# A change to a kernel

A Trainium2 kernel in raw Bass. Each change is traced through the code before it is run; then its result is given, and at the end why.

## The inputs

From the reference program:

~~~python
kernel_name = 'mk_conv_attn_hybrid_d4_conv_nchw512_r4_bdd4ac'
~~~

The reference program's inputs, by name, type and shape:

~~~text
x: float32 [2, 128, 16, 16]
L0_conv_wq: float32 [16, 128]
L0_conv_bq: float32 [16]
L0_conv_wk: float32 [16, 128]
L0_conv_bk: float32 [16]
L0_conv_wv: float32 [128, 128]
L0_conv_bv: float32 [128]
L0_conv_gamma_pos: float32 [1]
L0_conv_gamma_chan: float32 [1]
L0_conv_alpha: float32 [1]
L0_conv_beta: float32 [1]
L1_conv_weight: float32 [128, 128, 3, 3]
L1_conv_bias: float32 [128]
L1_conv_mask_weight: float32 [128]
L1_conv_filter: float32 [128, 1]
L2_attn_W_Q: float32 [128, 128]
L2_attn_b_Q: float32 [128]
L2_attn_W_K: float32 [128, 128]
L2_attn_b_K: float32 [128]
L2_attn_W_V: float32 [128, 128]
L2_attn_b_V: float32 [128]
L2_attn_W_O: float32 [128, 128]
L2_attn_b_O: float32 [128]
L2_ffn_Wr: float32 [8, 128]
L2_ffn_br: float32 [8]
L2_ffn_W1: float32 [8, 128, 256]
L2_ffn_b1: float32 [8, 256]
L2_ffn_W2: float32 [8, 256, 128]
L2_ffn_b2: float32 [8, 128]
L3_attn_l_in_w: float32 [384, 128]
L3_attn_l_in_b: float32 [384]
L3_attn_l_out_w: float32 [128, 128]
L3_attn_l_out_b: float32 [128]
L3_attn_g_in_w: float32 [384, 128]
L3_attn_g_in_b: float32 [384]
L3_attn_g_out_w: float32 [128, 128]
L3_attn_g_out_b: float32 [128]
L3_attn_ffn_w1: float32 [512, 128]
L3_attn_ffn_b1: float32 [512]
L3_attn_ffn_w2: float32 [128, 512]
L3_attn_ffn_b2: float32 [128]
L3_attn_ln1_g: float32 [128]
L3_attn_ln1_b: float32 [128]
L3_attn_ln2_g: float32 [128]
L3_attn_ln2_b: float32 [128]
L3_ffn_gate_w: float32 [128, 16]
L3_ffn_routing_bias: float32 [16]
L3_ffn_w1: float32 [16, 128, 1365]
L3_ffn_w2: float32 [16, 128, 1365]
L3_ffn_w3: float32 [16, 1365, 128]
L3_ffn_sw1: float32 [128, 1365]
L3_ffn_sw2: float32 [128, 1365]
L3_ffn_sw3: float32 [1365, 128]
~~~

## The kernel

This version passes the check below. Parts that the changes do not touch are left out, as marked.

~~~python
from contextlib import ExitStack
import concourse.bass as bass
from concourse import mybir
F32 = mybir.dt.float32
BF16 = mybir.dt.bfloat16
F32R = mybir.dt.float32r
ALU = mybir.AluOpType
ACT = mybir.ActivationFunctionType
AX = mybir.AxisListType
C = 128
B = 2
SIDE = 16
PIX = SIDE * SIDE
N = B * PIX
NT = N // 128
# ... lines 16 to 21 left out
E3, K3, H3 = 16, 4, 1365
HT = -(-H3 // 128)
H_LAST = H3 - (HT - 1) * 128
H_PAD = HT * 128
SLOTS = 128
# ... lines 27 to 30 left out
MIN_PAIRS = 7
MAX_PAIRS = 20
NI = MAX_PAIRS + 2
STEPS3 = 2 * NI
ROW_ID, ROW_WEIGHT, ROW_EXPERT, ROW_W = C, C + 1, C + 1 + K3, C + 1 + 2 * K3
GROUPS = [(0, 4), (4, 8), (8, HT)]
# ... lines 37 to 84 left out
    before = [ROWS4 * v + q + 1 for v in range(u) for q in range(ROWS4) if UNIT_BANKS[v][q] == UNIT_BANKS[u][r]]
# ... lines 86 to 88 left out
def build(nc, x_in, conv_w, taps_w, att_w, experts2_w, b2_w, l3_w, rows_w, sw1_in, sw2_in, sw3_in, w1_in, w2_in, w3_in, sorted_rows, out):
    with ExitStack() as ctx:
        sems = {}
        def sem(name):
            if name not in sems:
                sems[name] = ctx.enter_context(nc.semaphore(name))
            return sems[name]
# ... lines 96 to 155 left out
        blank = sb("blank", [128, ROW_W])
# ... lines 157 to 197 left out
        token_rows = sb("token_rows", [128, NT, ROW_W])
# ... lines 199 to 256 left out
        e3 = sb("e3", [128, NT, K3])
        s3 = sb("s3", [128, NT])
        lgm3 = sb("lgm3", [128, NT, K3])
        best = sb("best", [128, NT, 8])
        best_at = sb("best_at", [128, NT, 8], mybir.dt.uint32)
        best_no = token_rows[:, :, ROW_EXPERT:ROW_EXPERT + K3]
        same = room("mixture", [128, NT, K3, E3])
        chosen = sb("chosen", [128, NT, E3])
        chosen_bf = sb("chosen_bf", [128, NT, E3], BF16)
        place = sb("place", [128, NT, K3])
        place_of = sb("place_of", [128, NT, E3])
        pick = sb("pick", [128, 2, NT, SLOTS])
        place_blocks = sb("place_blocks", [128, NT, K3])
        run_base = sb("run_base", [128, NS, RUN])
        in_run = room("mixture", [128, NT * K3, NS * RUN])
        chosen_no = sb("chosen_no", [128, NT * K3])
        row_base = sb("row_base", [128, NT * K3])
        row_no = sb("row_no", [128, NT * K3], mybir.dt.int32)
        halves = sb("halves", [128, E3])
        keys3 = sb("keys3", [128, E3])
        keys_left = sb("keys_left", [128, E3])
        ranked = sb("ranked", [128, E3])
        placed = room("mixture", [128, E3, E3])
        run_key = sb("run_key", [128, NS * RUN])
        run_halves = sb("run_halves", [128, NS, RUN])
        run_expert = sb("run_expert", [128, NS, RUN])
        run_next = sb("run_next", [128, NS, RUN - 1])
        run_end = sb("run_end", [128, NS, RUN])
        reach = room("mixture", [128, NS, NI, RUN - 1])
        moved = room("mixture", [128, NS, NI, RUN - 1])
        past = room("mixture", [128, NS, NI])
        longest = sb("longest", [128, 2])
        plan = sb("plan", [128, 2, 2, NI, 2])
        plan_int = sb("plan_int", [1, 2, 2, NI, 2], mybir.dt.int32)
        pairs = sb("pairs", [128, 2])
        pairs_int = sb("pairs_int", [1, 2], mybir.dt.int32)
        w1 = [[sb(f"w1_0{x}", [128, H_PAD]) for x in range(2)], [late("late", [128, H_PAD]) for x in range(2)]]
        w2 = [[sb(f"w2_0{x}", [128, H_PAD]) for x in range(2)], [late("late", [128, H_PAD]) for x in range(2)]]
        w3 = [[sb(f"w3_0{x}", [128, HT, C]) for x in range(2)], [late("late", [128, HT, C]) for x in range(2)]]
        silu = room("mixture", [128, 2, 512])
        hs = room("mixture", [128, 3, N])
        he = room("mixture", [128, 2, HT, SLOTS])
        xe = room("mixture", [128, 2, SLOTS])
        outT = room("mixture", [128, B, PIX])
        slot_rows = sb("slot_rows", [128, 2, ROW_W])
        slot_blocks = sb("slot_blocks", [128, 2, C])
        spread = sb("spread", [128, 2, N], F32R)
        ye_hi = sb("ye_hi", [128, 2, C], F32R)
        ye_lo = sb("ye_lo", [128, 2, C], F32R)
        slot_weight = sb("slot_weight", [128, 2])
        slot_weights = sb("slot_weights", [128, K3])
        slot_expert = sb("slot_expert", [128, NI * 2])
        block = ctx.enter_context(nc.Block())
        @block.sync
        def _(sp):
            sp.dma_start(x0[:], x_in.rearrange("b c n -> c b n")).then_inc(sem("x_in"), 16)
            sp.dma_start(rows[:], rows_w.partition_broadcast(128)).then_inc(sem("rows_in"), 16)
            sp.dma_start(taps[:], taps_w).then_inc(sem("taps_in"), 16)
            sp.dma_start(att[:], att_w).then_inc(sem("att_in"), 16)
            sp.dma_start(b2[:], b2_w).then_inc(sem("b2_in"), 16)
            sp.dma_start(l3[:], l3_w).then_inc(sem("l3_in"), 16)
            for p in range(STEPS2):
                sp.dma_start(ew2[p][:], experts2_w[p, :, :]).then_inc(sem(f"ew2_in{p}"), 16)
            sp.wait_ge(sem("masks_made"), 1)
            sp.dma_start(sorted_rows.rearrange("k p w -> p k w"), blank[:].unsqueeze(1).broadcast_to([128, STEPS3, ROW_W]))\
                .then_inc(sem("rows_blank"), 16)
            for e in range(STEPS2, E2):
                p = e % STEPS2
                sp.wait_ge(sem("expert2_mm"), CREDIT + e - STEPS2 + 1)
                sp.dma_start(ew2[p][:], experts2_w[e, :, :]).then_inc(sem(f"ew2_in{p}"), 16)
            def load_up(p, x, a1, a2):
                sp.dma_start(w1[p][x][:, 0:H3], a1).then_inc(sem(f"up_in{p}{x}"), 16)
                sp.dma_start(w2[p][x][:, 0:H3], a2).then_inc(sem(f"up_in{p}{x}"), 16)
            def load_down(p, x, a3):
                sp.dma_start(w3[p][x][:, :, :].rearrange("p t d -> p (t d)"), a3).then_inc(sem(f"down_in{p}{x}"), 16)
            load_up(0, 0, sw1_in, sw2_in)
            load_down(0, 0, sw3_in)
            def up_weights(e):
                return (w1_in[bass.ds(e, 1), :, :].rearrange("e c h -> c (e h)"),
                        w2_in[bass.ds(e, 1), :, :].rearrange("e c h -> c (e h)"))
            def down_weights(e):
                return w3_in[bass.ds(e, 1), :, :].rearrange("e p h -> p (e h)")
            def expert(k, x):
                return sp.value_load(plan_int[0:1, 0, x, :, :].rearrange("a i l -> a (i l)")[:, bass.ds(k, 1)],
                                     min_val=0, max_val=E3 - 1)
            def is_other(k, x):
                return sp.value_load(plan_int[0:1, 1, x, :, :].rearrange("a i l -> a (i l)")[:, bass.ds(k, 1)],
                                     min_val=0, max_val=1)
            sp.wait_ge(sem("plan_ready"), 1)
            first = [expert(0, x) for x in range(2)]
            for x in range(2):
                load_up(1, x, *up_weights(first[x]))
            for x in range(2):
                load_down(1, x, down_weights(first[x]))
            second = [expert(1, x) for x in range(2)]
            load_up(0, 1, *up_weights(second[1]))
            load_down(0, 1, down_weights(second[1]))
            sp.wait_ge(sem("sb_mm"), HT)
# ... lines 355 to 376 stand in the diff
                    with sp.If(other[x] < 1):
                        sp.sem_inc(sem(f"up_in{p}{x}"), 32)
                sp.wait_ge(sem("down_mm"), k + 1)
                sp.sem_inc(sem("down_seen"), 1)
                for x in range(2):
                    with sp.If(other[x] > 0):
                        load_down(p, x, down_weights(e[x]))
                    with sp.If(other[x] < 1):
                        sp.sem_inc(sem(f"down_in{p}{x}"), 16)
            sp.wait_ge(sem("pairs_ready"), 1)
            n_pairs = sp.value_load(pairs_int[0:1, 0:1], min_val=MIN_PAIRS, max_val=MAX_PAIRS)
            with sp.Fori(1, n_pairs) as i:
                load_step(1, 2 * i)
                load_step(0, 2 * i + 1)
# ... lines 391 to 398 stand in the diff
        @block.gpsimd
        def _(pool):
            def select(out, pattern, base, mult, op, fill):
                return nc.gpsimd.affine_select(out=out, in_=out, compare_op=op, fill=fill, base=base, pattern=pattern,
                                               channel_multiplier=mult)
            made = [0]
            def make(ins):
                made[0] += 1
                ins.then_inc(sem("pool_step"), 1)
                pool.wait_ge(sem("pool_step"), made[0])
            nc.gpsimd.memset(ones_bf[:], 1.0).then_inc(sem("ones_bf_made"), 1)
            make(nc.gpsimd.memset(ident[:], 0.0))
            make(select(ident[:], [[-1, 128]], 0, 1, ALU.not_equal, 1.0))
            make(nc.gpsimd.memset(eps[:], EPS))
            nc.gpsimd.memset(ones[:], 1.0).then_inc(sem("ident_made"), 1)
            nc.gpsimd.memset(pad[:], 0.0).then_inc(sem("pad_made"), 1)
            g = group_mean[:].rearrange("p (g c) -> p g c", c=GROUP)
            make(nc.gpsimd.memset(group_mean[:], 1.0 / GROUP))
            make(select(g, [[-GROUP, C // GROUP], [0, GROUP]], 0, 1, ALU.is_ge, 0.0))
            make(select(g, [[GROUP, C // GROUP], [0, GROUP]], GROUP - 1, -1, ALU.is_ge, 0.0))
            nc.gpsimd.iota(ramp[:], pattern=[[1, SIDE]], base=1, channel_multiplier=0,
                           allow_small_or_imprecise_dtypes=True).then_inc(sem("group_made"), 1)
            g = head_block[:].rearrange("p (g c) -> p g c", c=HD)
            make(nc.gpsimd.memset(head_block[:], 1.0))
            make(select(g, [[-HD, HEADS], [0, HD]], 0, 1, ALU.is_ge, 0.0))
            make(select(g, [[HD, HEADS], [0, HD]], HD - 1, -1, ALU.is_ge, 0.0))
            make(nc.gpsimd.memset(head_mask[:], 1.0))
            make(select(head_mask[:], [[-HD, HEADS]], 0, 1, ALU.is_ge, 0.0))
            make(select(head_mask[:], [[HD, HEADS]], HD - 1, -1, ALU.is_ge, 0.0))
            make(nc.gpsimd.memset(tile_mask[:], 1.0))
            make(select(tile_mask[:], [[-32, ROWS4]], 0, 1, ALU.is_ge, 0.0))
            make(select(tile_mask[:], [[32, ROWS4]], 31, -1, ALU.is_ge, 0.0))
            make(nc.gpsimd.memset(q_edge[:], 0.0))
            make(nc.gpsimd.memset(before2[:], 1.0))
            make(select(before2[:], [[1, E2], [-1, E2]], -1, 0, ALU.is_ge, 0.0))
            make(nc.gpsimd.memset(den_row[:], 0.0))
            make(select(den_row[:], [[-32, 4]], -HD, 1, ALU.not_equal, 1.0))
            make(nc.gpsimd.memset(band[:], 0.0))
            make(select(band[:], [[-1, 128]], WINDOW, 1, ALU.is_ge, MASKED))
            make(select(band[:], [[1, 128]], WINDOW, -1, ALU.is_ge, MASKED))
            make(nc.gpsimd.memset(edge_band[:], 0.0))
            make(select(edge_band[:], [[HEADS, EDGE_K]], HEADS - 1, -1, ALU.is_ge, MASKED))
            make(select(edge_band[:], [[-HEADS, EDGE_K]], 2 * WINDOW * HEADS, 1, ALU.is_ge, MASKED))
            make(nc.gpsimd.tensor_copy(ident_bf[:], ident[:]))
            make(nc.gpsimd.memset(earlier_bf[:], 1.0))
            make(select(earlier_bf[:], [[1, 128]], -1, -1, ALU.is_ge, 0.0))
            make(nc.gpsimd.iota(slot_no[:], pattern=[[1, (BLOCKS + 1) * HALF]], base=0, channel_multiplier=0,
                                allow_small_or_imprecise_dtypes=True))
            make(nc.gpsimd.iota(minus_expert[:], pattern=[[-1, E3]], base=0, channel_multiplier=0,
                                allow_small_or_imprecise_dtypes=True))
            make(nc.gpsimd.memset(blank[:], 0.0))
            make(nc.gpsimd.iota(token_rows[:, :, ROW_ID:ROW_ID + 1], pattern=[[128, NT], [0, 1]], base=1,
                                channel_multiplier=1, allow_small_or_imprecise_dtypes=True))
            make(nc.gpsimd.iota(stream_at[:], pattern=[[HALF, 2], [SLOTS, 2], [0, RUN]], base=0, channel_multiplier=0,
                                allow_small_or_imprecise_dtypes=True))
            make(nc.gpsimd.memset(order[:], 0.0))
            for (x, l), ranks in STREAMS.items():
                for j, r in enumerate(ranks):
                    to = (2 * x + l) * RUN + j
                    make(nc.gpsimd.memset(order[:, to, r:r + 1], 1.0))
            pool.sem_inc(sem("masks_made"), 1)
            pool.wait_ge(sem("pad_ready"), B)
            for x in range(2):
                make(nc.gpsimd.memset(w1[0][x][:, H3:H_PAD], 0.0))
                make(nc.gpsimd.memset(w2[0][x][:, H3:H_PAD], 0.0))
            make(nc.gpsimd.memset(nmax3[:], 0.0))
            make(nc.gpsimd.memset(vg[:], 0.0))
            make(nc.gpsimd.memset(vl[:], 0.0))
            make(nc.gpsimd.memset(vg[:, :, :, HD:HD + 1], 1.0))
            make(nc.gpsimd.memset(vl[:, :, :, HD:HD + 1], 1.0))
            pool.sem_inc(sem("values_made"), 1)
            pool.wait_ge(sem("plan_ready"), 1)
            for x in range(2):
                make(nc.gpsimd.memset(w1[1][x][:, H3:H_PAD], 0.0))
                make(nc.gpsimd.memset(w2[1][x][:, H3:H_PAD], 0.0))
            pool.sem_inc(sem("values_made"), 1)
            pool.wait_ge(sem("rows_blank"), 16)
            pool.wait_ge(sem("row_no_ready"), 1)
            every_row = sorted_rows.rearrange("k p w -> (k p) w")
            for t in range(NT):
                for c in range(K3):
                    at = t * K3 + c
                    nc.gpsimd.indirect_dma_start(every_row, bass.IndirectOffsetOnAxis(ap=row_no[:, at:at + 1], axis=0),
                                                 token_rows[:, t, :], None).then_inc(sem("rows_sorted"), 16)
        @block.tensor
        def _(pe):
# ... lines 485 to 490 left out
            pe.sem_inc(sem("expert2_mm"), CREDIT)
            pe.sem_inc(sem("down_mm"), 1)
            pe.sem_inc(sem("scatter_mm"), 1)
            pe.sem_inc(sem("b3_mm"), len(GROUPS))
# ... lines 495 to 906 left out
            def shared_up(t):
# ... lines 908 to 913 left out
                mm(bank[2 + t % 2][:, :], w2[0][0][:, 128 * t:128 * t + 128], yt[:], start=True, stop=True)\
                    .then_inc(sem("sb_mm"), 1)
            def shared_down(t):
                m = 128 if t < HT - 1 else H_LAST
# ... lines 918 to 934 left out
            def gather_first(k):
                pe.wait_ge(sem("pick_ready"), 2 * k + 2)
                for t in range(NT):
                    last = mm(bank[5 + k][:, 0:ROW_W], pick[:, k, t, :], token_rows[:, t, :], start=(t == 0),
                              stop=(t == NT - 1))
                last.then_inc(sem("first_rows_mm"), 1)
            def turn_rows(p):
                tr(bank[4 if p else 6][:, 0:SLOTS], slot_rows[:, p, 0:C], ident[:]).then_inc(sem("xe_mm"), 1)
# ... lines 943 to 945 left out
            for t in range(HT):
# ... lines 947 to 949 left out
                if t == HT - 1:
# ... lines 951 to 956 left out
            for p in range(2):
                pe.sem_inc(sem(f"rows_in{p}"), 16 * (C // 32 + 1))
            for p in range(2):
                turn_rows(1 - p)
            shared_down(HT - 1).then_inc(sem("down_mm"), 1)
            def compute(p, k, uses, last_step=False):
# ... lines 963 to 966 left out
                for g, (t0, t1) in enumerate(GROUPS):
                    slot = (3 * (1 - p) + g) % 2
                    pe.wait_ge(sem("he_ready"), 3 * k + g + 1)
                    for w, b, name in ((w1, slot, "a3_mm"), (w2, 2 + slot, "b3_mm")):
# ... lines 971 to 980 left out
                pe.wait_ge(sem("spread_ready"), k + 1)
# ... lines 982 to 984 left out
                for t in range(HT):
# ... lines 986 to 988 left out
                    m = 128 if t < HT - 1 else H_LAST
                    for x in range(2):
                        r = HALF * x
                        last = mm(bank[5][r:r + HALF, 0:C], he[0:m, p, t, r:r + HALF], w3[p][x][0:m, t, :],
                                  start=(t == 0), stop=(t == HT - 1), tile_position=(0, r))
                last.then_inc(sem("down_mm"), 1)
            n_pairs = pe.value_load(pairs_int[0:1, 0:1], min_val=MIN_PAIRS, max_val=MAX_PAIRS)
            with pe.Fori(0, n_pairs) as i:
                compute(1, 2 * i, i + 1)
                compute(0, 2 * i + 1, i + 1)
            single = pe.value_load(pairs_int[0:1, 1:2], min_val=0, max_val=1)
            with pe.If(single > 0):
                compute(1, 2 * n_pairs, n_pairs + 1, last_step=True)
                pe.wait_ge(sem("ye_ready"), 2 * n_pairs + 2)
                scatter(1).then_inc(sem("out_mm"), 1)
            with pe.If(single < 1):
                pe.wait_ge(sem("ye_ready"), 2 * n_pairs + 1)
                scatter(0).then_inc(sem("out_mm"), 1)
        @block.scalar
        def _(act):
# ... lines 1009 to 1012 left out
            act.sem_inc(sem("h2_ready"), 2 * CREDIT)
# ... lines 1014 to 1048 left out
                    act.wait_ge(sem("yT_mm"), NT * turn_of(k) + 2 * half + 2)
                    copy(yT[k][:, PIX * half:PIX * half + PIX], bank[b + half][:, 0:PIX])\
                        .then_inc(sem("yT_ready"), 1)
            deviation(LN_ATT2)
            ln_copy(LN_ATT2, 4)
            for b in range(B):
                last = copy(t2[:, 2 * b:2 * b + 2, :].rearrange("p t c -> p (t c)"), bank[7 if b else 3][:, 0:PIX])
            last.then_inc(sem("t2_ready"), 1)
            prepare(ACT.Exp)
            for b in range(B):
                act.wait_ge(sem("knmax_ready"), 1)
                nc.scalar.activation(ek[:, b, :], bank[0][:, PIX * b:PIX * b + PIX], ACT.Exp, bias=knmax[:, b:b + 1],
                                     accum_out=sek[:, b:b + 1]).then_inc(sem("ek_ready"), 1)
            act.wait_ge(sem("ekT_mm"), 1)
            copy(ekT[:].rearrange("p t c -> p (t c)"), bank[3][:, :]).then_inc(sem("ekT_ready"), 1)
            act.wait_ge(sem("att2_ready"), 1)
            nc.scalar.activation(eq[:].rearrange("p t c -> p (t c)"), qs[:].rearrange("p g c -> p (g c)"), ACT.Exp)\
                .then_inc(sem("eq_ready"), 1)
            act.wait_ge(sem("eqT_mm"), 1)
            copy(eqT[:], bank[3][:, :]).then_inc(sem("eqT_ready"), 1)
            act.wait_ge(sem("attended2_mm"), 2)
            copy(num2[:], bank[6][:, :]).then_inc(sem("num2_ready"), 1)
            deviation(LN_FFN2)
            ln_copy(LN_FFN2, 4)
            act.wait_ge(sem("logits_ready"), 1)
            nc.scalar.activation(e2[:], lg2[:], ACT.Exp).then_inc(sem("exps_ready"), 1)
            prepare(ACT.Gelu)
            with act.Fori(0, E2 // STEPS2) as i:
                for p in range(STEPS2):
                    e = STEPS2 * i + p
                    act.wait_ge(sem(f"ew2_in{p}"), 16 * i + 16)
                    act.wait_ge(sem("expert2_mm"), e + 1)
                    for half in range(2):
                        h = 2 * (p % 2) + half
                        act.wait_ge(sem("hidden2_mm"), 2 * e + half + 1)
                        nc.scalar.activation(h2[:, h, :], bank[4 + h][:, :], ACT.Gelu,
                                             bias=ew2[p][:, 4 * C + half:4 * C + half + 1]).then_inc(sem("h2_ready"), 1)
            act.wait_ge(sem("comb2T_mm"), 1)
            copy(comb2T[:], bank[0][0:E2, :]).then_inc(sem("comb2T_ready"), 1)
            deviation(LN_ATT3)
            prepare(ACT.Exp)
            ln_copy(LN_ATT3, 2)
            def queries(s, half):
                act.wait_ge(sem("q3_mm"), 2 * s + half + 1)
                nc.scalar.activation(q3[s][half][:], bank[5 + 2 * half][:, :], ACT.Identity,
                                     bias=c3("gl"[s] + "_bq")[:, half:half + 1]).then_inc(sem("qk3_ready"), 1)
            queries(0, 0)
            queries(0, 1)
            act.wait_ge(sem("key_bias_made"), 1)
            for half in range(HALVES):
                act.wait_ge(sem("k3_mm"), HALVES + half + 1)
                nc.scalar.activation(k3[1][half][:], bank[4 + 2 * half][:, :], ACT.Identity, scale=HD ** -0.5,
                                     bias=key_bias_scaled[:, half:half + 1]).then_inc(sem("qk3_ready"), 1)
                queries(1, half)
            for b in range(B):
                act.wait_ge(sem("edge_max"), 1)
                nc.scalar.activation(p_edge[0:EDGE, b, :], bank[7][0:EDGE, EDGE_K * b:EDGE_K * b + EDGE_K], ACT.Exp,
                                     bias=nmax_edge[0:EDGE, b:b + 1]).then_inc(sem("edge3_ready"), 1)
            act.wait_ge(sem("edge3_mm"), 2)
            copy(p_edgeT[0:EDGE_K, :, :].rearrange("p b n -> p (b n)"), bank[7][0:EDGE_K, 128:128 + B * EDGE])\
                .then_inc(sem("edge3_ready"), 1)
            for u in range(len(UNITS)):
                if u >= 2:
                    act.wait_ge(sem("attend3"), ATTENDED[u - 2])
                for r in range(ROWS4):
                    act.wait_ge(sem("scoreT_mm"), 2 * u + r // 2 + 1)
                    nc.scalar.activation(p3[:, u % 2, r, :], bank[UNIT_BANKS[u][r]][:, :], ACT.Exp).then_inc(sem("exp3"), 1)
            deviation(LN_MID3)
            ln_copy(LN_MID3, 5)
            for f in range(FT):
                act.wait_ge(sem("ff3_mm"), f + 1)
                nc.scalar.activation(hf3[:, f, :], bank[1 + f][:, :], ACT.Relu, bias=c3("ffn_b1")[:, f:f + 1])\
                    .then_inc(sem("hf3_ready"), 1)
            deviation(LN_END3)
            deviation(LN_FFN3)
            ln_copy(LN_FFN3, 5)
            act.wait_ge(sem("logits_ready"), 2)
            nc.scalar.activation(e3[:], lgm3[:], ACT.Exp).then_inc(sem("exps_ready"), 1)
            for t in range(HT):
                act.wait_ge(sem("sa_mm"), t + 1)
# ... lines 1129 to 1135 stand in the diff
                    act.wait_ge(sem("a3_mm"), 3 * k + g + 1)
# ... lines 1137 to 1142 stand in the diff
                    .then_inc(sem("ye_hi_ready"), 1)
            act.wait_ge(sem("pairs_ready"), 1)
            n_pairs = act.value_load(pairs_int[0:1, 0:1], min_val=MIN_PAIRS, max_val=MAX_PAIRS)
            with act.Fori(0, n_pairs) as i:
                activate(1, 2 * i)
# ... lines 1148 to 1154 stand in the diff
            ts = nc.vector.tensor_scalar
            stt = nc.vector.scalar_tensor_tensor
            done = [0]
            def note(ins):
                done[0] += 1
                ins.then_inc(sem("dve_step"), 1)
            def settle(ins=None):
                if ins is not None:
                    note(ins)
                dve.wait_ge(sem("dve_step"), done[0])
            def flat(x):
                return x.rearrange("p a b -> p (a b)")
            dve.sem_inc(sem("y2_added"), CREDIT)
            dve.sem_inc(sem("he_ready"), CREDIT)
            dve.sem_inc(sem("ye_ready"), 1)
            dve.sem_inc(sem("spread_ready"), 1)
            dve.wait_ge(sem("conv_in"), 16)
            note(tt(mix[:, 0:1], cc("alpha"), cc("gamma_pos"), ALU.mult))
            note(tt(mix[:, 1:2], cc("beta"), cc("gamma_chan"), ALU.mult))
            note(stt(mix[:, 2:3], cc("alpha"), 1.0, cc("beta"), ALU.add, ALU.add))
            settle(stt(mask_w[:], cc("filter"), 1.0, cc("mask_weight"), ALU.is_equal, ALU.mult))
            note(ts(mask_w[:], mask_w[:], -2.0 / (SIDE - 1), None, ALU.mult))
            dve.wait_ge(sem("project0_mm"), 2)
            ts(k0[:], bank[1][0:C8, :], cc("bk")[0:C8, :], None, ALU.add).then_inc(sem("qk0_ready"), 1)
            dve.wait_ge(sem("rows_in"), 16)
            dve.wait_ge(sem("project0_mm"), 4)
            tt(v0T[:], bank[2][:, :].rearrange("p (t c) -> p t c", t=NT), row("bv", NT), ALU.add)\
                .then_inc(sem("v0_ready"), 1)
            for b in range(B):
                dve.wait_ge(sem("energy_mm"), b + 1)
                nc.vector.tensor_reduce(nmax0[:, b, :], bank[4 + b][:, :].rearrange("p (t n) -> p t n", t=2), AX.X,
                                        ALU.max, negate=True).then_inc(sem("nmax0_ready"), 1)
            dve.wait_ge(sem("energyc_mm"), 1)
            nc.vector.tensor_reduce(minc[:], bank[6][:, 0:B * C].rearrange("p (b n) -> p b n", b=B), AX.X, ALU.min)\
                .then_inc(sem("minc_ready"), 1)
            for b in range(B):
                dve.wait_ge(sem("exp0"), 2 * b + 2)
                settle(nc.vector.reciprocal(sum0[:, b, :], sum0[:, b, :]))
                settle(ts(sum0[:, b, :], sum0[:, b, :], mix[:, 0:1], None, ALU.mult))
                for t in range(2):
                    ts(p0[:, b, t, :], p0[:, b, t, :], sum0[:, b, t:t + 1], None, ALU.mult).then_inc(sem("p0_ready"), 2)
            dve.wait_ge(sem("expc"), B)
            settle(nc.vector.reciprocal(sumc[:], sumc[:]))
            settle(ts(sumc[:], sumc[:], mix[:, 1:2], None, ALU.mult))
            for b in range(B):
                ts(pc[:, b, :], pc[:, b, :], sumc[:, b:b + 1], None, ALU.mult).then_inc(sem("pc_ready"), 1)
            dve.wait_ge(sem("pcT_mm"), 1)
            nc.vector.tensor_copy(flat(pcT[:]), bank[2][:, 0:B * C]).then_inc(sem("pcT_ready"), 1)
            for b in range(B):
                dve.wait_ge(sem("layer0_mm"), b + 1)
                settle(stt(x1[:, b, :], x0[:, b, :], mix[:, 2:3], bank[7 - 4 * b][:, 0:PIX], ALU.mult, ALU.add))
                settle(nc.vector.bn_stats(gst[:, b, :], x1[:, b, :]))
                note(nc.vector.bn_aggr(gmv[:, b, :], gst[:, b, :]))
            settle()
            dve.sem_inc(sem("moments_ready"), 1)
            dve.wait_ge(sem("group_made"), 1)
            for b in range(B):
                grid = x1[:, b, :].rearrange("p (h w) -> p h w", h=SIDE)
                note(nc.vector.tensor_reduce(sums[:, 0, b, :], grid, AX.X, ALU.add))
                note(nc.vector.tensor_reduce(sums[:, 1, b, :], grid.rearrange("p h w -> p w h"), AX.X, ALU.add))
            dve.wait_ge(sem("group_mm"), 1)
            note(tt(gdev[:], gmv[:, :, 0], bank[0][:, 0:B], ALU.subtract))
            settle(nc.vector.tensor_copy(gm[:], bank[0][:, 0:B]))
            settle(tt(gdev[:], gdev[:], gdev[:], ALU.mult))
            tt(gdev[:], gdev[:], gmv[:, :, 1], ALU.add).then_inc(sem("moments_ready"), 1)
            note(nc.vector.tensor_reduce(total[:], sums[:, 0, :, :], AX.X, ALU.add))
            settle(tt(weighted[:].rearrange("p k b h -> p (k b) h"), sums[:].rearrange("p k b h -> p (k b) h"),
                      ramp[:].unsqueeze(1).broadcast_to([128, 2 * B, SIDE]), ALU.mult))
            dve.wait_ge(sem("group_mm"), 2)
            ts(gvar[:], bank[1][:, 0:B], EPS, None, ALU.add).then_inc(sem("gvar_ready"), 1)
            settle(nc.vector.tensor_reduce(moment[:], weighted[:], AX.X, ALU.add))
            note(stt(total[:], gm[:], -float(PIX), total[:], ALU.mult, ALU.add))
            note(stt(moment[:], gm[:].unsqueeze(1).broadcast_to([128, 2, B]), -float(SIDE * sum(range(SIDE + 1))),
                     moment[:], ALU.mult, ALU.add))
            dve.wait_ge(sem("gsd_ready"), 1)
            def newton(r, r0, v, tmp):
                settle(tt(tmp, r0, r0, ALU.mult))
                settle(stt(tmp, tmp, -0.5, v, ALU.mult, ALU.mult))
                settle(stt(r, tmp, 1.5, r0, ALU.add, ALU.mult))
            dve.wait_ge(sem("gvar_ready"), 1)
# ... lines 1235 to 1377 left out
            with dve.Fori(0, E2 // STEPS2) as i:
                for p in range(STEPS2):
# ... lines 1380 to 1382 left out
                    for t in range(NT):
                        last = stt(t4[:, t, :], bank[2 + p % 2][:, 128 * t:128 * t + 128],
                                   comb2[:, t, bass.ds(e, 1)], t4[:, t, :], ALU.mult, ALU.add)
                    last.then_inc(sem("t4_added"), 1)
                    dve.wait_ge(sem("t4_added"), e + 2)
                    dve.sem_inc(sem("y2_added"), 1)
# ... lines 1389 to 1494 left out
            tt(lgm3[:], best[:, :, 0:K3], best[:, :, 0:1].broadcast_to([128, NT, K3]), ALU.subtract)\
                .then_inc(sem("logits_ready"), 1)
            def choose_experts():
# ... lines 1498 to 1500 left out
                settle(nc.vector.tensor_copy(best_no, best_at[:, :, 0:K3]))
                note(nc.vector.tensor_copy(chosen_no[:].rearrange("p (t c) -> p t c", c=K3), best_at[:, :, 0:K3]))
                settle(tt(same[:], slot_no[:, 0:E3].unsqueeze(1).unsqueeze(1).broadcast_to([128, NT, K3, E3]),
                          best_no.unsqueeze(3).broadcast_to([128, NT, K3, E3]), ALU.is_equal))
                settle(nc.vector.tensor_reduce(chosen[:], same[:].rearrange("p t c e -> p t e c"), AX.X, ALU.add))
                nc.vector.tensor_copy(chosen_bf[:], chosen[:]).then_inc(sem("chosen_ready"), 1)
            def shared(t):
                dve.wait_ge(sem("sb_mm"), t + 1)
# ... lines 1509 to 1512 left out
            def weigh():
# ... lines 1514 to 1516 left out
                note(tt(token_rows[:, :, ROW_WEIGHT:ROW_WEIGHT + K3], e3[:],
                        s3[:].unsqueeze(2).broadcast_to([128, NT, K3]), ALU.mult))
            def find_places():
                settle(tt(same[:], same[:], bank[6][:, 0:NT * E3].rearrange("p (t e) -> p t e", e=E3).unsqueeze(2)
                          .broadcast_to([128, NT, K3, E3]), ALU.mult))
# ... lines 1522 to 1528 left out
            def choose_first(k, x):
                e = dve.value_load(plan_int[0:1, 0, x, 0, k:k + 1], min_val=0, max_val=E3 - 1)
                tt(pick[:, k, :, HALF * x:HALF * x + HALF], slot_no[:, 0:HALF].unsqueeze(1).broadcast_to([128, NT, HALF]),
                   place_of[:, :, bass.ds(e, 1)].broadcast_to([128, NT, HALF]), ALU.is_equal).then_inc(sem("pick_ready"), 1)
            def copy_first(k):
                dve.wait_ge(sem("first_rows_mm"), k + 1)
                nc.vector.tensor_copy(slot_rows[:, 1 - k, :], bank[5 + k][:, 0:ROW_W]).then_inc(sem("first_rows_in"), 1)
            def find_rows():
                settle(tt(run_base[:], run_end[:], run_halves[:], ALU.subtract))
                settle(stt(run_base[:], run_base[:], float(2 * SLOTS), stream_at[:], ALU.mult, ALU.add))
                settle(tt(in_run[:], chosen_no[:].unsqueeze(2).broadcast_to([128, NT * K3, NS * RUN]),
                          flat(run_expert[:]).unsqueeze(1).broadcast_to([128, NT * K3, NS * RUN]), ALU.is_equal))
                settle(tt(in_run[:], in_run[:], flat(run_base[:]).unsqueeze(1).broadcast_to([128, NT * K3, NS * RUN]),
# ... lines 1542 to 1570 left out
            def plan_experts():
# ... lines 1572 to 1578 left out
                dve.sem_inc(sem("plan_ready"), 1)
            def count_pairs():
# ... lines 1581 to 1587 left out
                dve.sem_inc(sem("pairs_ready"), 1)
            def copy_tokens(p, k, uses=1, first=False):
# ... lines 1590 to 1592 left out
                else:
                    dve.wait_ge(sem("ye_ready"), k)
                    dve.wait_ge(sem(f"rows_in{p}"), 16 * (C // 32 + 1) * uses)
                    nc.vector.transpose(xe[:, p, :], slot_blocks[:, p, :])
                stt(slot_weights[:], slot_rows[:, p, ROW_EXPERT:ROW_EXPERT + K3], slot_expert[:, bass.ds(k, 1)],
                    slot_rows[:, p, ROW_WEIGHT:ROW_WEIGHT + K3], ALU.is_equal, ALU.mult,
                    accum_out=slot_weight[:, p:p + 1]).then_inc(sem("xe_ready"), 1)
            def spread_slots(p, k):
                dve.wait_ge(sem("scatter_mm"), k + 1)
                ts(spread[:, p, :], slot_no[:, 1:N + 1], slot_rows[:, p, ROW_ID:ROW_ID + 1], None, ALU.is_equal)\
                    .then_inc(sem("spread_ready"), 1)
            def multiply(p, k, uses, last_step=False):
# ... lines 1605 to 1614 left out
                if not last_step:
# ... lines 1616 to 1643 left out
            note(nc.vector.transpose(slot_blocks[:, 0, :], bank[6][:, 0:SLOTS]))
            settle()
            n_pairs = dve.value_load(pairs_int[0:1, 0:1], min_val=MIN_PAIRS, max_val=MAX_PAIRS)
            with dve.Fori(0, n_pairs) as i:
                multiply(1, 2 * i, i + 1)
                multiply(0, 2 * i + 1, i + 1)
            single = dve.value_load(pairs_int[0:1, 1:2], min_val=0, max_val=1)
            with dve.If(single > 0):
                multiply(1, 2 * n_pairs, n_pairs + 1, last_step=True)
            dve.wait_ge(sem("out_mm"), 1)
            nc.vector.tensor_copy(flat(outT[:]), bank[7][:, :]).then_inc(sem("out_ready"), 1)
def launch_arrays(inputs):
# ... lines 1656 to 1695 left out
    def by_partition(w):
        tall = np.zeros((w.shape[0], HT * 128, C), np.float32)
        tall[:, 0:H3, :] = w
        return tall.reshape(w.shape[0], HT, 128, C).transpose(0, 2, 1, 3).reshape(w.shape[0], 128, HT * C)
# ... lines 1700 to 1716 left out
def kernel(**inputs):
# ... lines 1718 to 1724 left out
    sorted_rows = nc.dram_tensor("sorted_rows", (STEPS3, SLOTS, ROW_W), F32, kind="Internal").ap()
    build(nc, *args, sorted_rows, out)
    got = run_bass_kernel_spmd(nc, [arrays], core_ids=[0])
    return got.results[0]["out"].reshape(B, C, SIDE, SIDE)
~~~

## The check

Each version is built for the chip and then run in the instruction-level simulator with its race detector on. The run must end, and the outputs must be finite and agree with the reference within bounds. A version can fail by a data race, a semaphore race, a deadlock, NaN or inf, wrong values, a read of memory that it has not written, or a refusal by the build. The simulator fills memory that was never written with NaN and refuses most reads of bytes that still belong to an earlier tile. The race detector takes semaphore waits and drains, with what follows from them, as order. Queue order serves between TensorE's matmuls and transposes, except in the row-tile case below; on another engine it does not order a compute instruction's write after an earlier compute instruction's read, whatever the distance. It also counts as data races, when nothing orders them, two engines on one PSUM bank and 32-partition quadrant, reads included; two matmuls from different row tiles of one tiling mode into one bank and quadrant; and two Pool instructions in which different Q7 cores both read or both write the same 16 partitions, the cores being counted from each operand's start partition. A wait on an engine's compute instruction covers its earlier compute instructions. Most reads of SBUF or PSUM bytes last written under another tensor's name are refused, padding included.

## Change 1, to the kernel above

~~~diff
--- before.py
+++ after.py
@@ -355,22 +355,11 @@
             load_up(0, 0, *up_weights(second[0]))
             sp.wait_ge(sem("down_mm"), 2)
             load_down(0, 0, down_weights(second[0]))
-            def load_blocks(p, rows_of):
-                for j in range(C // 32):
-                    sp.dma_start(slot_blocks[32 * j:32 * j + 32, p, :].rearrange("s (i c) -> s i c", c=32),
-                                 rows_of[:, 32 * j:32 * j + 32].rearrange("(i s) c -> s i c", s=32))\
-                        .then_inc(sem(f"rows_in{p}"), 16)
-            def load_rows(p, k):
-                sp.wait_ge(sem("spread_ready"), k)
-                sp.wait_ge(sem("rows_sorted"), 16 * NT * K3)
-                rows_of = sorted_rows[bass.ds(k, 1), :, :].rearrange("k p w -> (k p) w")
-                load_blocks(p, rows_of)
-                sp.dma_start(slot_rows[:, p, C:ROW_W], rows_of[:, C:ROW_W]).then_inc(sem(f"rows_in{p}"), 16)
             def load_step(p, k):
                 e = [expert(k, x) for x in range(2)]
                 other = [is_other(k, x) for x in range(2)]
                 sp.wait_ge(sem("b3_mm"), 3 * k)
-                load_rows(p, k)
+                sp.sem_inc(sem("down_seen"), 1)
                 for x in range(2):
                     with sp.If(other[x] > 0):
                         load_up(p, x, *up_weights(e[x]))
@@ -391,8 +380,6 @@
             single = sp.value_load(pairs_int[0:1, 1:2], min_val=0, max_val=1)
             with sp.If(single > 0):
                 load_step(1, 2 * n_pairs)
-            with sp.If(single < 1):
-                load_rows(1, 2 * n_pairs)
             sp.wait_ge(sem("out_ready"), 1)
             sp.dma_start(out.rearrange("b c n -> c b n"), outT[:]).then_inc(sem("out_stored"), 16)
             sp.wait_ge(sem("out_stored"), 16)
@@ -1129,7 +1116,16 @@
                 if t >= 2:
                     act.wait_ge(sem("hs_ready"), t - 1)
                 nc.scalar.activation(silu[:, t % 2, :], bank[t % 2][:, :], ACT.Silu).then_inc(sem("s_silu"), 1)
-            def activate(p, k):
+            def load_rows(p, k):
+                act.wait_ge(sem("spread_ready"), k)
+                act.wait_ge(sem("rows_sorted"), 16 * NT * K3)
+                rows_of = sorted_rows[bass.ds(k, 1), :, :].rearrange("k p w -> (k p) w")
+                for j in range(C // 32):
+                    nc.scalar.dma_start(slot_blocks[32 * j:32 * j + 32, p, :].rearrange("s (i c) -> s i c", c=32),
+                                        rows_of[:, 32 * j:32 * j + 32].rearrange("(i s) c -> s i c", s=32))\
+                        .then_inc(sem(f"rows_in{p}"), 16)
+                nc.scalar.dma_start(slot_rows[:, p, C:ROW_W], rows_of[:, C:ROW_W]).then_inc(sem(f"rows_in{p}"), 16)
+            def activate(p, k, last_step=False):
                 for g, (t0, t1) in enumerate(GROUPS):
                     slot = (3 * (1 - p) + g) % 2
                     n = SLOTS * (t1 - t0)
@@ -1137,6 +1133,8 @@
                     act.wait_ge(sem("he_ready"), 3 * k + g + 1)
                     nc.scalar.activation(silu[:, slot, 0:n], bank[slot][:, 0:n], ACT.Silu)\
                         .then_inc(sem("silu_ready"), 1)
+                if not last_step:
+                    load_rows(p, k + 2)
                 act.wait_ge(sem("xe_ready"), k + 1)
                 act.wait_ge(sem("down_mm"), k + 3)
                 nc.scalar.activation(ye_hi[:, p, :], bank[5][:, 0:C], ACT.Copy, scale=slot_weight[:, p:p + 1])\
@@ -1148,7 +1146,7 @@
                 activate(0, 2 * i + 1)
             single = act.value_load(pairs_int[0:1, 1:2], min_val=0, max_val=1)
             with act.If(single > 0):
-                activate(1, 2 * n_pairs)
+                activate(1, 2 * n_pairs, last_step=True)
         @block.vector
         def _(dve):
             tt = nc.vector.tensor_tensor
~~~

### Trace

1. The hunks in order.
 - SP: `load_blocks` and `load_rows` are removed. In `load_step`, `load_rows(p, k)` becomes `sp.sem_inc(sem("down_seen"), 1)`.
 - SP tail: the `single < 1` branch with `load_rows(1, 2 * n_pairs)` is removed.
 - ACT: a `load_rows` appears with the same waits, the same five DMAs into `slot_blocks[:, p]` and `slot_rows[:, p, C:]`, and the same `rows_in{p}` increments.
 - ACT: `activate` calls `load_rows(p, k + 2)` between the silu groups and the `xe_ready` wait, unless `last_step`.
 - ACT tail: the single step passes `last_step=True`.

2. Is every set of rows still loaded? Before, SP loaded k = 2 .. 2n-1 in the loop, then k = 2n in either branch. Now ACT loads k+2 for k = 0 .. 2n-1, which is 2 .. 2n+1. With n = 7 the sets are 2 .. 15 where the old ones were 2 .. 14. Parity holds: `activate(1, 2i)` loads 2i+2 into p = 1, and `activate(0, 2i+1)` loads 2i+3 into p = 0. Nothing is missing; set 2n+1 is extra.

3. Is set 2n+1 in bounds? `sorted_rows` has STEPS3 = 2 * 22 = 44 sets. With n = 20 the last k is 39, so the index is 41. Even a loose bound of i = 20 gives 43. SP fills all 44 sets from `blank`. Pool waits `rows_blank` before its scatters, and ACT waits `rows_sorted` at 16 * 4 * 4 = 256, one increment of 16 for each of the 16 scatters. The bytes are written and ordered.

4. Do the DMAs overwrite bytes still being read? `spread_ready` starts at 1 and `spread_slots(p, k)` raises it to k+2. ACT waits for k+2 in `load_rows(p, k + 2)`, hence for spread k. For k = 0 the wait is 2, for k = 7 it is 9, for k = 2n-1 it is 2n+1. The printed readers of buffer p for step k are the DVE transpose and `stt` in `copy_tokens`, and the `ts` in `spread_slots` reading ROW_ID. The first two must precede compute k, and the last raises the semaphore itself. This is the threshold the removed code used for the same destination set, so issuing from ACT does not weaken it. PE's `turn_rows` reads precede the loop, and the old tail branch `load_rows(1, 2 * n_pairs)` had no `b3_mm` wait of its own.

5. Did the lost `b3_mm` wait protect the row buffers? In the loop SP waited for 3k before loading. That semaphore reports the w1/w2 matmuls, whose printed weight operands are w1/w2. In the loop the row buffers feed PE through `xe` and `spread`, written by DVE, and before the loop through `turn_rows`. The spread wait suffices.

6. Did the weight loads need the removed waits? `load_up` overwrites w1/w2 of step k-2. `b3_mm` starts at 3 and gains 3 per step, so after step k-2 it is 3 + 3(k-1) = 3k, and the wait stays. `load_down` waits `down_mm` at k+1: 1 preset, 1 shared, k-1 steps. That is unchanged. Neither needs `spread_ready`.

7. Does the second `down_seen` increment upset a waiter? The name appears in the printed text only as an SP increment. No printed wait uses it. It puts an SP instruction between the `b3_mm` wait and the If, as the existing one does after `down_mm`. A waiter in the omitted lines cannot be excluded, though none shows.

8. `rows_in{p}` counting. PE adds 16 * 5 = 80 to each. The load of set 2 adds 80, and the consumer waits 80 * 2 = 160. Set 4 goes out only after spread 2, which follows the DVE wait of 160. Set 3 on p = 0 has its own semaphore. At the middle and at the end each new batch of five follows the previous full-count wait, so no partial sum can satisfy a wait. The Trainium skill's DMA page says only the full count means the data landed, and the full count is what is awaited.

9. Can ACT's new wait close a cycle? In `activate(k)` ACT waits for spread k before producing `ye_hi` k. Spread k needs `scatter_mm` at k+1: preset 1 plus the scatters in compute 0 .. k-1. The newest of those needs the `ye` of step k-2, already produced. PE in compute k waits `spread_ready` k+1, that is spread k-1. DVE's rows for k+1 were issued in `activate(k-1)`, before `ye_hi` k-1.

10. Remaining question: does DVE place spread k before its wait on `ye_hi` k? Those lines of `multiply` are left out. The PE tail waits only `ye_ready` at 2n+2 before `scatter(1)`, so spread precedes the `ye_ready` increment. Whether it precedes the `ye_hi_ready` wait is not shown. Nothing printed puts it after. The opposite order would hang at k = 0.

11. Does DVE need set k+1 or k+2 within `multiply(k)`? The old no-single case loaded nothing beyond 2n. `multiply(0, 2n-1)` is not a last step, so it can ask only for 2n, supplied by `activate(1, 2n-2)`. With a single step, `activate(1, 2n, last_step=True)` loads nothing and `multiply` skips its copy. The tails agree.

12. The unused set 2n+1 lands in p = 0 after spread 2n-1. The single step works on p = 1, and in the other case only `scatter(0)` remains, with its spread already written. No printed reader touches those bytes. Nobody awaits its last `rows_in0` count, but no later printed wait or reuse depends on it.

13. Legality: the DMA page allows plain DMAs from ACT beside SP on the hardware path. No cast or accumulate occurs, and the partition slices are the same four blocks of 32. ACT already runs loops and value loads, and k+2 is a plain index expression.

14. Weighed: no certain fault is found. The riskiest new access is ACT's DMA into `slot_rows[:, p]` and `slot_blocks[:, p]`, closed by `act.wait_ge(sem("spread_ready"), k)`. The main residual risk is a hang through the unseen order in `multiply`; the unawaited final load comes second. The forecast is that the version passes.

Verdict before the run: it passes the check (chance of passing: 84 in 100).

### Result

The version failed with a semaphore race.

~~~text
SemaphoreRace: The program ends on core 0 but no engine of the core is ordered after these semaphore increments. Wait for each on core 0 before the program ends (a plain Pool drain also waits for Pool's own DMAs):
  semaphore $217 rows_in0: Activation (I-2566) (incremented it to 816), Activation (I-2571) (incremented it to 832), Activation (I-2576) (incremented it to 848), 1 more, and last Activation (I-2586) (incremented it to 880)
~~~

## Trying a fix

Step 12 names the unawaited load but wrongly clears it. Of the message's rows_in0 values, 880 is 80 from PE plus ten ACT loads of 80, so `n_pairs` is 10. Increments 816 to 880 belong to set 21; ACT must wait for 80 * (n_pairs + 1) before the program ends.

~~~diff
--- before.py
+++ after.py
@@ -1148,4 +1148,5 @@
             with act.If(single > 0):
                 activate(1, 2 * n_pairs, last_step=True)
+            act.wait_ge(sem("rows_in0"), 16 * (C // 32 + 1) * (n_pairs + 1))
         @block.vector
         def _(dve):
~~~

The last ACT wait covers all five final increments for every pair count, in both tails. `rows_in1` ends with set 2n, which DVE likely awaits in the last looped `multiply`. The wait cannot hang: the final load's spread threshold is reached before ACT passes it. The remaining risks are a register-valued threshold on ACT, a form already used in `load_rows`, and a fault hidden behind this end-of-program report. Chance of passing: 88 in 100.

The patched version passed the check.

The pass confirms that the unawaited batch on `rows_in0` was the fault; the patched version was not run on a chip. The patch cures it and keeps the whole change, but also the surplus transfer, for which ACT now waits at its end. "ACT must wait" is too strong: another engine's wait would do, or skipping the load in the last `activate(0, 2 * i + 1)`.

## Why change 1 failed

The rule comes from the message: every DMA increment must be ordered before the program ends. Before the change, SP's row loads on p = 0 stopped at set 2n-1, which a step consumes after waiting for the full count, and the tail branch loaded set 2n into p = 1.

On a chip the output does not read set 21. The DMA page says landing is known only at the full count, so the transfer could in principle outlive the program. What that would do there was not run.

The trace in hindsight. Step 12 reached the exact place and closed it wrongly. It assumed that only a later reader or reuse makes an unawaited increment matter. The check lists a semaphore race apart from a data race, and that class and the kernel's own closing `sp.wait_ge(sem("out_stored"), 16)` after its last store pointed the other way.

Step 8 was false for the end: "the full count is what is awaited" fails for the batch of set 2n+1. Step 2 had already called that set extra, so the pieces were on the page. Step 14 then ranked it second, below a hang.

The hang of step 10 did not occur: the patched version still issues the row loads from ACT before `ye_hi`, and it passed.

To carry over. When a prefetch of a later step moves into a loop body, run the last trip on each buffer and find a wait for every DMA increment issued there. Under this checker a surplus load into an unread buffer still fails if no engine of the core is ordered after its increment before the program ends.
